# A change to a kernel

A Trainium2 kernel in raw Bass. Each change is traced through the code before it is run; then its result is given, and at the end why.

## The inputs

From the reference program:

~~~python
kernel_name = 'mk_xattn_ffn_d1_seqx_r2_a4c3f5'
~~~

The reference program's inputs, by name, type and shape:

~~~text
x: float32 [16, 256, 512]
ctx_768: float32 [16, 256, 384]
L0_xattn_ln1_g: float32 [512]
L0_xattn_ln1_b: float32 [512]
L0_xattn_ln2_g: float32 [384]
L0_xattn_ln2_b: float32 [384]
L0_xattn_Wq: float32 [512, 512]
L0_xattn_bq: float32 [512]
L0_xattn_Wk: float32 [384, 512]
L0_xattn_bk: float32 [512]
L0_xattn_Wv: float32 [384, 512]
L0_xattn_bv: float32 [512]
L0_xattn_Wo: float32 [512, 512]
L0_xattn_bo: float32 [512]
L0_ffn_fast_b: float32 [16, 16]
L0_ffn_w_fc: float32 [2048, 512]
L0_ffn_w_proj: float32 [512, 2048]
L0_ffn_u: float32 [2048, 16]
L0_ffn_v: float32 [16, 512]
L0_ffn_gate: float32 []
~~~

## The kernel

This version passes the check below. Parts that the changes do not touch are left out, as marked.

~~~python
from contextlib import ExitStack
import concourse.bass as bass
from concourse import mybir
P = 128
ALU = mybir.AluOpType
ACT = mybir.ActivationFunctionType
F32 = mybir.dt.float32
F32R = mybir.dt.float32r
BF16 = mybir.dt.bfloat16
AX_X = mybir.AxisListType.X
HI, LO = 0, 1
EPS = 1e-5
TILES = 4
TOK = TILES * P
# ... lines 15 to 17 left out
NFF = 16
ATTENTION = ([("n1T", t) for t in range(4)] + [("n2T", t) for t in range(4)]
# ... lines 20 to 46 left out
def bank_before(b, unit):
    seq, bank = unit_list(b), bank_of(b, unit)
    for u in reversed(seq[:seq.index(unit)]):
        if bank_of(b, u) == bank:
            return b, u
    if isinstance(b, int) and b < 0:
        return None
    for u in reversed(unit_list(b - 1)):
# ... lines 55 to 62 stand in the diff
}
assert [s for h in sorted(PLACED) for s in PLACED[h] if isinstance(s, tuple)] == ATTENTION
def body_steps(attention, leftover):
    out = [("x", 0), "nX2", ("x", 1), "nX3"]
    if leftover:
        out += [("down-", NFF - 2)]
    out += [("x", 2), ("x", 3)]
    if leftover:
        out += [("down-", NFF - 1)]
# ... lines 72 to 81 stand in the diff
            out += [("down", j - 2)]
        out += PLACED.get(2 * j + 1, []) if attention else []
# ... lines 84 to 109 stand in the diff
    DC = ctx_768.shape[2]
    E = Wq.shape[1]
    HID = w_fc.shape[0]
    RK = fast_b.shape[0]
    KD, KC, KE = D // P, DC // P, E // P
    NG = NB * S // TOK
    assert S == 256 and D == 512 and E == 512 and HID == NFF * P and RK == 16 and NG == 8
    SM = float(E) ** -0.5
    x_in = x.rearrange("(g c) (p t) d -> g p c (t d)", c=2, t=2)
    ctx_in = ctx_768.rearrange("(g c) (p t) d -> g p c (t d)", c=2, t=2)
    out_v = out.rearrange("(g c) (p t) d -> g c p (t d)", c=2, t=2)
    with ExitStack() as stack:
        def sb(name, shape, dt=F32, where=stack):
            return where.enter_context(nc.sbuf_tensor(name, shape, dt))
        def sem(name):
            return stack.enter_context(nc.semaphore(name))
        fcT = sb("fcT", [P, KD, HID], F32R)
        projT = sb("projT", [P, NFF, D], F32R)
        M = sb("M", [P, 2, KD, DC], F32R)
        Wvo = sb("Wvo", [P, 2, KC, D], F32R)
        uT = sb("uT", [P, HID], F32R)
        FB = sb("FB", [P, KD, P], F32R)
        ident = sb("ident", [P, P])
        identb = sb("identb", [P, P], BF16)
        sprow = sb("sprow", [P, D])
        crow = sb("crow", [P, D])
# ... lines 136 to 142 stand in the diff
        urs = sb("urs", [P, NFF])
        g1c = sb("g1c", [P, KD])
        b1c = sb("b1c", [P, KD])
        g2c = sb("g2c", [P, KC])
        b2c = sb("b2c", [P, KC])
        bqc = sb("bqc", [P, KE])
        bvc = sb("bvc", [P, KE])
        bqp = sb("bqp", [P, KE])
        bvp = sb("bvp", [P, KE])
        gatec = sb("gatec", [P, 1])
# ... lines 153 to 167 left out
        ctxb = sb("ctxb", [P, TILES, DC])
        xb = sb("xb", [P, TILES, D])
        pbuf = sb("pbuf", [P, TILES, S])
        nrm = sb("nrm", [P, 2, D])
        tstack = sb("tstack", [P, TOK], F32R)
        x2a = sb("x2a", [P, TILES, D])
        yb = pbuf[:, :, :].rearrange("p (y h) s -> p y (h s)", y=2)
        setup = ExitStack()
        wring = sb("wring", [P, 2, 4, D], F32, setup)
# ... lines 177 to 194 stand in the diff
        n1T = sb("n1T", [P, 2, KD, TOK], F32R)
        n2T = sb("n2T", [P, 2, KC, TOK], F32R)
        tT = sb("tT", [P, 2, KC, TOK], F32R)
        pT = sb("pT", [P, 2, 2, 2, S], F32R)
        rbuf = sb("rbuf", [P, 2, TOK])
        x2b = sb("x2b", [P, TILES, D])
# ... lines 201 to 211 stand in the diff
        stored = sem("stored")
        const_ready = sem("const_ready")
        job_full = sem("job_full")
        job_act = sem("job_act")
        job_dve = sem("job_dve")
        own = sem("dve_chain")
        pool_own = sem("pool_chain")
        abs_done = sem("abs_done")
# ... lines 220 to 226 stand in the diff
        diag_made = sem("diag_made")
        sprow_full = sem("sprow_full")
        unit_full = sem("unit_full")
        unit_act = sem("unit_act")
        unit_dve = sem("unit_dve")
        var_made = sem("var_made")
        rstd_made = sem("rstd_made")
        n1_made = sem("n1_made")
        n2_made = sem("n2_made")
        xn_made = sem("xn_made")
        res_made = sem("residual_made")
        up_full = sem("up_full")
        relu_made = sem("relu_made")
        square_made = sem("square_made")
        sqhi_made = sem("square_hi_made")
        sqlo_made = sem("square_lo_made")
# ... lines 243 to 253 stand in the diff
                return ("act",) if n % 2 == 0 else ("dve",)
            return ("act", "dve") if kind in ("M", "wvo", "fb") else ("dve",)
        def job_count(n, engine):
            return sum(engine in job_engines(i) for i in range(n + 1))
        def job_read(e, n):
            last = job_engines(n)[-1]
            e.wait_ge(job_act if last == "act" else job_dve, job_count(n, last))
        PIECES = 2 * NFF
        bodies = dict(attention=True, leftover=True)
        def run_bodies(e, steps):
            steps(-1, prologue_steps())
            steps(0, body_steps(True, False))
            with e.Fori(0, (NG - 2) // 2) as pair:
                for odd in (1, 0):
# ... lines 268 to 281 stand in the diff
                sp.dma_start(wring[:, g % 2, :, :], src).then_inc(ring_in[g % 2], 16)
            def load_next(b):
                sp.wait_ge(n1_made, 4 * (b + 2))
                sp.wait_ge(res_made, 4 * (b + 2))
                sp.dma_start(xb[:, :, :].rearrange("p (c t) d -> p c (t d)", c=2), x_in[b + 2]).then_inc(x_in_s, 16)
                sp.wait_ge(unit_full, n_full(b, ("n2T", 3)))
                sp.dma_start(ctxb[:, :, :].rearrange("p (c t) d -> p c (t d)", c=2), ctx_in[b + 2]).then_inc(ctx_in_s, 16)
            def store(g, tiles_of):
                for c in range(2):
                    sp.wait_ge(y_added, 4 * g + 2 * c + 2)
# ... lines 292 to 305 stand in the diff
                    store(2 * pair + 1 - odd, 1 - odd)
                    load_next(2 * pair + 2 - odd)
            store(4, 0)
            load_next(5)
            store(5, 1)
            store(6, 0)
            store(7, 1)
            sp.wait_ge(stored, 32 * NG)
        @block.gpsimd
        def _(pool):
# ... lines 316 to 323 left out
            def steps(b, todo, odd=None):
                g = b + 1
                par = 0 if isinstance(b, int) and b < 0 else (odd + 1) % 2 if odd is not None else (b + 1) % 2
                for st in todo:
                    roots = {"xstats": (0, xrs[:, :]), "cstats": (1, crs[:, :])}
# ... lines 329 to 331 left out
                        pool.wait_ge(var_made, NROOT * g + n + 1)
                        nc.gpsimd.tensor_tensor(var, var, mhalf[:, 0:var.shape[1]], ALU.pow).then_inc(rstd_made, 1)
# ... lines 334 to 340 stand in the diff
                            pool.wait_ge(stored, 32 * b)
                        for t in range(TILES):
# ... lines 343 to 350 left out
            for t in range(TILES):
                pool.wait_ge(y_made, 4 * (NG - 1) + t + 1)
# ... lines 353 to 371 stand in the diff
                                         ACT.Copy).then_inc(job_act, 1)
                elif kind == "wkT":
                    nc.scalar.activation(WkT[:, :, c * P:(c + 1) * P], bank[:, :].rearrange("p (k n) -> p k n", k=KE),
                                         ACT.Copy).then_inc(job_act, 1)
                elif kind == "wvT":
# ... lines 377 to 383 stand in the diff
                    nc.scalar.activation(Wvo[:, HI, c, :], bank[:, :], ACT.Copy, scale=g2c[:, c:c + 1]
                                         ).then_inc(job_act, 1)
                elif kind == "fb":
                    nc.scalar.activation(FB[:, :, 0:64], bank[:, 0:KD * 64].rearrange("p (k n) -> p k n", k=KD),
                                         ACT.Copy).then_inc(job_act, 1)
            def unit(b, un):
# ... lines 390 to 403 left out
                if kind == "x":
                    if isinstance(b, int) and b == 0 and t == 0:
                        act.wait_ge(tern_made, PIECES)
                    nc.scalar.activation(xnT[:, HI, :, cols], wide, ACT.Copy).then_inc(unit_act, 1)
                elif kind == "L":
                    nc.scalar.activation(tstack[:, :], bank[:, :], ACT.Copy).then_inc(unit_act, 1)
                elif kind == "n1T":
                    nc.scalar.activation(n1T[:, HI, :, cols], wide, ACT.Copy).then_inc(unit_act, 1)
                elif kind == "n2T":
                    nc.scalar.activation(n2T[:, HI, :, cols], wide[:, 0:KC, :], ACT.Copy).then_inc(unit_act, 1)
# ... lines 414 to 416 left out
                elif kind == "v":
                    nc.scalar.activation(vo[:, HI, t, :], bank[:, :], ACT.Copy).then_inc(unit_act, 1)
                elif kind == "pT":
                    nc.scalar.activation(pT[:, HI, t, :, :], bank[:, :].rearrange("p (j q) -> p j q", j=2),
                                         ACT.Copy).then_inc(unit_act, 1)
            def steps(b, todo, odd=None):
                for st in todo:
# ... lines 424 to 428 left out
                    elif kind == "up":
                        act.wait_ge(up_full, NFF * b + j + 1)
                        if not (isinstance(b, int) and b == 0 and j < 2):
                            act.wait_ge(sqlo_made, NFF * b + j - 1)
                        nc.scalar.activation(rbuf[:, j % 2, :], banks[f"H{j % 2}"][:, :], ACT.Relu,
                                             scale=scf[:, j:j + 1]).then_inc(relu_made, 1)
                    elif kind == "hi":
                        act.wait_ge(square_made, NFF * b + j + 1)
                        if not (isinstance(b, int) and b == 0 and j < 2):
# ... lines 438 to 443 stand in the diff
                            if 4 * j + i >= 2:
# ... lines 445 to 459 stand in the diff
                                             ).then_inc(ut_stored, 1)
            run_bodies(act, steps)
        @block.vector
        def _(dve):
            OWN_PRO, OWN_BODY = [None], [None]
            chain = {"base": 0, "n": 0}
            def link(ins):
                chain["n"] += 1
                ins.then_inc(own, 1)
                dve.wait_ge(own, chain["base"] + chain["n"])
# ... lines 470 to 481 stand in the diff
                    nc.vector.tensor_copy(WqT[:, :, c * P:(c + 1) * P], wide).then_inc(job_dve, 1)
                elif kind == "wkT":
                    nc.vector.tensor_copy(WkT[:, :, c * P:(c + 1) * P], wide).then_inc(job_dve, 1)
# ... lines 485 to 490 stand in the diff
                    link(nc.vector.tensor_tensor(bvp[:, :], bank[:, 0:KE], bvc[:, :], ALU.add))
                    for k in range(KE):
                        last = nc.vector.tensor_scalar(bvrep[:, k, :], ones[:, :], bvp[:, k:k + 1], None, ALU.mult)
                    last.then_inc(job_dve, 1)
                elif kind == "M":
                    dve.wait_ge(job_act, job_count(n, "act"))
                    nc.vector.scalar_tensor_tensor(out=M[:, LO, c, :], in0=bank[:, 0:DC], scalar=g1c[:, c:c + 1],
                                                   in1=M[:, HI, c, :], op0=ALU.mult, op1=ALU.subtract
                                                   ).then_inc(job_dve, 1)
                elif kind == "tb":
                    nc.vector.tensor_copy(tbias[:, :], bank[:, 0:KC]).then_inc(job_dve, 1)
                elif kind == "wvo":
                    dve.wait_ge(job_act, job_count(n, "act"))
                    nc.vector.scalar_tensor_tensor(out=Wvo[:, LO, c, :], in0=bank[:, :], scalar=g2c[:, c:c + 1],
                                                   in1=Wvo[:, HI, c, :], op0=ALU.mult, op1=ALU.subtract
                                                   ).then_inc(job_dve, 1)
                elif kind == "co":
                    nc.vector.tensor_tensor(crow[:, :], bank[:, :], borow, ALU.add).then_inc(job_dve, 1)
                elif kind == "fb":
# ... lines 510 to 521 stand in the diff
                wide = bank[:, :].rearrange("p (k n) -> p k n", k=4)
                cols = slice(t * P, (t + 1) * P)
                if kind == "s":
                    dve.wait_ge(unit_full, n_full(b, un))
                    link(nc.vector.tensor_reduce(rowmax[:, t:t + 1], bank[:, 0:S], AX_X, ALU.max))
                    nc.vector.tensor_scalar(nmax[:, t:t + 1], rowmax[:, t:t + 1], -SM, None, ALU.mult
# ... lines 528 to 562 left out
                elif kind == "pT":
                    nc.vector.tensor_tensor(pT[:, LO, t, :, :], bank[:, :].rearrange("p (j q) -> p j q", j=2),
                                            pT[:, HI, t, :, :], ALU.subtract).then_inc(unit_dve, 1)
                    link(nc.vector.reciprocal(rinv[:, 2 * t:2 * t + 2], rowsum[:, 2 * t:2 * t + 2]))
            cur = {"par": 0}
            def evacuate(g, t):
                if t == 0:
                    dve.wait_ge(down_full, NFF * (g + 1))
# ... lines 571 to 574 left out
            def steps(b, todo, odd=None):
# ... lines 576 to 586 left out
                    chain["n"] = 0
                for st in todo:
# ... lines 589 to 594 stand in the diff
                            last = nc.vector.bn_stats(xst[:, t, :], xb[:, t, :])
                        link_to_aggr(last)
                        for t in range(TILES):
                            last = nc.vector.bn_aggr(xmv[:, t, :], xst[:, t, :])
                        link(last)
                        nc.vector.tensor_scalar(xrs[:, :], xmv[:, :, 1], 1.0 + EPS, EPS * EPS, ALU.mult, ALU.add
                                                ).then_inc(var_made, 1)
                    elif kind == "cstats":
                        dve.wait_ge(ctx_in_s, 16 * (g + 1))
                        for t in range(TILES):
                            last = nc.vector.bn_stats(cst[:, t, :], ctxb[:, t, :])
                        link_to_aggr(last)
                        for t in range(TILES):
                            last = nc.vector.bn_aggr(cmv[:, t, :], cst[:, t, :])
                        link(last)
                        nc.vector.tensor_scalar(crs[:, :], cmv[:, :, 1], EPS, None, ALU.add).then_inc(var_made, 1)
                    elif kind[:2] == "nx":
                        t = int(kind[2])
                        if t >= 2:
                            dve.wait_ge(unit_full, n_full(b, ("n1T", t - 2)))
# ... lines 615 to 618 left out
                        nc.vector.tensor_scalar(nrm[:, t % 2, :], xb[:, t, :], xmv[:, t, 0:1], xrs[:, t:t + 1],
                                                ALU.subtract, ALU.mult).then_inc(n1_made, 1)
                    elif kind[:2] == "nc":
# ... lines 622 to 624 left out
                        nc.vector.tensor_scalar(ctxb[:, t, :], ctxb[:, t, :], cmv[:, t, 0:1], crs[:, t:t + 1],
                                                ALU.subtract, ALU.mult).then_inc(n2_made, 1)
                    elif kind[:2] == "nX":
# ... lines 628 to 632 left out
                        nc.vector.tensor_scalar(nrm[:, t % 2, :], x2[here][:, t, :], nmv[:, t, 0:1], nrs[:, t:t + 1],
                                                ALU.subtract, ALU.mult).then_inc(xn_made, 1)
# ... lines 635 to 637 left out
                    elif kind == "sq":
                        dve.wait_ge(relu_made, NFF * b + j + 1)
                        nc.vector.tensor_tensor(rbuf[:, j % 2, :], rbuf[:, j % 2, :], rbuf[:, j % 2, :], ALU.mult
                                                ).then_inc(square_made, 1)
                    elif kind == "lo":
                        dve.wait_ge(sqhi_made, NFF * b + j + 1)
                        nc.vector.tensor_tensor(qbuf[:, j % 2, LO, :], rbuf[:, j % 2, :], qbuf[:, j % 2, HI, :],
                                                ALU.subtract).then_inc(sqlo_made, 1)
                    elif kind == "scale":
                        dve.wait_ge(abs_done, 4 * j + 4)
                        if j < 4:
                            sc, n = scf[:, 4 * j:4 * j + 4], 4
                            link(nc.vector.tensor_scalar(sc, asum[:, j, :], 1.0 / D, EPS, ALU.mult, ALU.max))
                        else:
# ... lines 652 to 672 stand in the diff
                                                     urs[:, :].unsqueeze(2).broadcast_to([P, NFF, RK]), ALU.mult))
                        link(nc.vector.tensor_copy(uhi[:, :, :], u_s[:, :, :]))
                        for i in range(4):
                            nc.vector.tensor_copy(unat[:, :, 2 * i, :], uhi[:, :, :])
                            last = nc.vector.tensor_tensor(unat[:, :, 2 * i + 1, :], u_s[:, :, :], uhi[:, :, :],
                                                           ALU.subtract)
                        last.then_inc(unat_made, 1)
                    elif kind == "sprow":
                        dve.wait_ge(ut_full, 4)
                        for t in range(KD):
# ... lines 683 to 689 stand in the diff
            run_bodies(dve, steps)
            for t in range(TILES):
                evacuate(NG - 1, t)
# ... lines 693 to 714 stand in the diff
                                           start=(k == 0), stop=(k == KD - 1))
                elif kind == "bv":
                    for e in range(KE):
                        for k in range(KC):
                            mm = pe.matmul(bank[:, e:e + 1], Wv_s[:, k, e * P:(e + 1) * P], b2c[:, k:k + 1],
                                           start=(k == 0), stop=(k == KC - 1))
# ... lines 721 to 733 left out
                elif kind == "wvo":
                    if c == 0:
                        pe.wait_ge(wo_in, 16)
                        for last in (JOBS.index(("wvT", KC - 2)), JOBS.index(("wvT", KC - 1))):
                            job_read(pe, last)
                    for k in range(KE):
                        mm = pe.matmul(bank[:, :], WvT[:, k, c * P:(c + 1) * P], Wo_s[:, k, :],
                                       start=(k == 0), stop=(k == KE - 1))
                elif kind == "co":
                    job_read(pe, JOBS.index(("bv", 0)))
# ... lines 744 to 754 stand in the diff
                return mm
            THREE = [(HI, HI), (HI, LO), (LO, HI)]
            def unit(b, un):
                kind, t = un
                name = bank_of(b, un)
                bank = banks[name]
                before = bank_before(b, un)
# ... lines 762 to 769 stand in the diff
                    if before[1][0] == "s":
                        pe.wait_ge(unit_act, n_act(*before))
                    else:
                        pe.wait_ge(unit_dve, n_dve(*before))
                if kind in ("x", "n1T", "n2T"):
                    src, made = {"x": (nrm[:, t % 2, :], xn_made), "n1T": (nrm[:, t % 2, :], n1_made),
                                 "n2T": (ctxb[:, t, :], n2_made)}[kind]
                    pe.wait_ge(made, 4 * (b if kind == "x" else b + 1) + t + 1)
# ... lines 778 to 786 stand in the diff
                    c = t // 2
                    if t == 0:
                        pe.wait_ge(unit_dve, n_dve(b, ("t", 2)))
# ... lines 790 to 795 stand in the diff
                    pe.wait_ge(unit_act, n_act(b, ("s", 2 * t + 1)))
                    for j in range(2):
                        for q in range(2):
                            mm = pe.transpose(bank[:, j * S + q * P:j * S + (q + 1) * P],
                                              pbuf[:, 2 * t + q, j * P:(j + 1) * P], ident[:, :])
                elif kind == "a":
                    c, q = t // 2, t % 2
                    pe.wait_ge(unit_dve, max(n_dve(-1, ("v", 2 * c + 1)), n_dve(-1, ("pT", c)))
                               if isinstance(b, int) and b < 0 else n_dve(b, ("pT", c)))
                    mm = products(bank[:, :], [(pT[:, w, c, j, q * P:(q + 1) * P], vo[:, m, 2 * c + j, :])
                                               for j in range(2) for w, m in THREE])
                mm.then_inc(unit_full, 1)
            def down(b, j):
# ... lines 809 to 815 stand in the diff
                    for h in (HI, LO):
                        mm = pe.matmul(banks[f"O{t}"][:, :], qbuf[:, j % 2, h, t * P:(t + 1) * P], projT[:, j, :],
                                       start=(j == 0 and h == HI), stop=(j == NFF - 1 and h == LO))
                mm.then_inc(down_full, 1)
            def steps(b, todo, odd=None):
                for st in todo:
# ... lines 822 to 827 stand in the diff
                        elif j >= 2:
                            pe.wait_ge(relu_made, NFF * b + j - 1)
                        for k in range(KD):
                            for h in (HI, LO):
                                pe.matmul(banks[f"H{j % 2}"][:, :], fcT[:, k, j * P:(j + 1) * P], xnT[:, h, k, :],
# ... lines 833 to 837 left out
                        pe.matmul(banks[f"H{j % 2}"][:, :], uT[:, j * P:(j + 1) * P], tstack[:, :],
# ... lines 839 to 841 left out
                    elif kind == "down-":
                        down(b - 1, j)
# ... lines 844 to 850 stand in the diff
                        mm.then_inc(tern_turned, 1)
# ... lines 852 to 857 stand in the diff
                            mm = pe.transpose(banks[f"H{j % 2}"][:, i * P:(i + 1) * P],
                                              unat[:, 4 * j + i, :, :].rearrange("p i r -> p (i r)"), ident[:, :])
                        mm.then_inc(ut_full, 1)
                    elif kind == "sprow":
                        pe.wait_ge(ut_stored, 4)
                        pe.wait_ge(diag_made, 1)
                        for t in range(KD):
# ... lines 865 to 871 stand in the diff
_INS = ['x', 'ctx_768', 'L0_xattn_ln1_g', 'L0_xattn_ln1_b', 'L0_xattn_ln2_g', 'L0_xattn_ln2_b', 'L0_xattn_Wq',
        'L0_xattn_bq', 'L0_xattn_Wk', 'L0_xattn_bk', 'L0_xattn_Wv', 'L0_xattn_bv', 'L0_xattn_Wo', 'L0_xattn_bo',
        'L0_ffn_fast_b', 'L0_ffn_w_fc', 'L0_ffn_w_proj', 'L0_ffn_u', 'L0_ffn_v', 'L0_ffn_gate']
_OUTS = [((16, 256, 512), 'float32')]
def kernel(**inputs):
# ... lines 877 to 882 left out
    for name in _INS:
        a = _np.ascontiguousarray(inputs[name])
        arrays[f"in_{name}_dram"] = a
        args.append(nc.dram_tensor(f"in_{name}_dram", a.shape, _mybir.dt.from_np(a.dtype), kind="ExternalInput").ap())
    for i, (shape, dtype) in enumerate(_OUTS):
        dt = _mybir.dt.from_np(_np.dtype(dtype))
        args.append(nc.dram_tensor(f"out_{i}_dram", shape, dt, kind="ExternalOutput").ap())
# ... lines 890 to 893 left out
~~~

## The check

Each version is built for the chip and then run in the instruction-level simulator with its race detector on. The run must end, and the outputs must be finite and agree with the reference within bounds. A version can fail by a data race, a semaphore race, a deadlock, NaN or inf, wrong values, a read of memory that it has not written, or a refusal by the build. The simulator fills memory that was never written with NaN and refuses most reads of bytes that still belong to an earlier tile. The race detector takes semaphore waits and drains, with what follows from them, as order. Queue order serves between TensorE's matmuls and transposes, except in the row-tile case below; on another engine it does not order a compute instruction's write after an earlier compute instruction's read, whatever the distance. It also counts as data races, when nothing orders them, two engines on one PSUM bank and 32-partition quadrant, reads included; two matmuls from different row tiles of one tiling mode into one bank and quadrant; and two Pool instructions in which different Q7 cores both read or both write the same 16 partitions, the cores being counted from each operand's start partition. A wait on an engine's compute instruction covers its earlier compute instructions. Most reads of SBUF or PSUM bytes last written under another tensor's name are refused, padding included.

## Change 1, to the kernel above

~~~diff
--- before.py
+++ after.py
@@ -55,8 +55,8 @@
         if bank_of(b - 1, u) == bank:
             return b - 1, u
 PLACED = {
-    0: ["xstats", "nx0"], 1: ["nx1", ("n1T", 0)], 2: [("n1T", 1), "nx2", "cstats"], 3: [("n1T", 2), "nx3", "nc0"],
-    4: [("n1T", 3), "nc1", "nc2"], 5: [("n2T", 0), "nc3"], 6: [("n2T", 1)], 7: [("n2T", 2)], 8: [("n2T", 3)],
+    0: ["cstats", "nx0"], 1: ["nx1", ("n1T", 0)], 2: [("n1T", 1), "nx2", "nc0"], 3: [("n1T", 2), "nx3", "nc1"],
+    4: [("n1T", 3), "nc2"], 5: [("n2T", 0), "nc3"], 6: [("n2T", 1)], 7: [("n2T", 2)], 8: [("n2T", 3), "residual"],
     10: [("t", 0)], 11: [("t", 1)], 12: [("t", 2)], 14: [("s", 0)], 15: [("s", 1)], 16: [("v", 0)],
     17: [("v", 1)], 18: [("pT", 0)], 19: [("s", 2)], 20: [("s", 3)], 21: [("v", 2)], 22: [("v", 3)],
     23: [("a", 0), "nX0"], 24: [("a", 1), "nX1"], 25: [("pT", 1)], 27: [("a", 2)], 28: [("a", 3)],
@@ -72,10 +72,10 @@
     out += [("L", 0)]
     for j in range(NFF):
         out += [("up", j)]
+        if j == 0 and attention:
+            out += ["xstats"]
         if j == 0 and leftover:
             out += ["out"]
-        if j == 0 and attention:
-            out += ["residual", "load"]
         out += PLACED.get(2 * j, []) if attention else []
         out += [("sq", j), ("hi", j)]
         if j >= 2:
@@ -84,26 +84,37 @@
         out += [("lo", j)]
     return out
 def prologue_steps():
-    out = ["xstats", "cstats", "nx0", "nx1", "nc0", "nc1", "nc2", "nc3"]
-    slots = [[u] for u in ATTENTION]
-    for s in slots:
-        if s[0] in (("n1T", 0), ("n1T", 1)):
-            s.append(f"nx{s[0][1] + 2}")
-        if s[0] in (("a", 0), ("a", 1)):
-            s.append(f"nX{s[0][1]}")
-    slots[0].append("residual")
-    slots[8].append("load")
-    pieces = []
+    def jobs(kind, n=1):
+        return [("job", JOBS.index((kind, c))) for c in range(n)]
+    head = jobs("wqT", 4) + ["gainK"] + jobs("wkT", 3) + jobs("bq") + ["xstats"]
+    main = [[jobs("M", 4)[0], "nx0", "nx1"], [jobs("M", 4)[1], "cstats"], [jobs("M", 4)[2], "nc0", "nc1"],
+            [jobs("M", 4)[3], "nc2", "nc3"], jobs("tb")]
+    rest = {("n1T", 0): ["nx2"] + jobs("wvT", 3)[:1], ("n1T", 1): ["nx3"] + jobs("wvT", 3)[1:2],
+            ("n1T", 2): jobs("wvT", 3)[2:], ("n1T", 3): jobs("bv"), ("n2T", 0): jobs("wvo", 3)[:1],
+            ("n2T", 1): jobs("wvo", 3)[1:2], ("n2T", 2): jobs("wvo", 3)[2:], ("n2T", 3): jobs("co"),
+            ("t", 0): jobs("fb"), ("v", 0): ["residual"], ("a", 0): ["nX0"], ("a", 1): ["nX1"]}
+    for u in ATTENTION:
+        main.append([u] + rest.get(u, []))
+    pieces = [("abs", 0), ("scale", 0), ("abs", 1), ("sign", 0)]
     for g in range(8):
-        pieces += [("abs", g), ("scale", g)] + [("piece", 4 * g + i) for i in range(4)]
+        for i in range(4):
+            j = 4 * g + i
+            if i == 3 and g < 7:
+                pieces += [("scale", g + 1)]
+            pieces += [("sign", j + 1)] * (j < 31) + [("piece", j)] + [("store", j - 1)] * (j > 0)
+        if g < 6:
+            pieces += [("abs", g + 2)]
         if g == 4:
             pieces += ["uprep"] + [("ut", i) for i in range(4)]
-    done = 0
-    for n, s in enumerate(slots):
-        want = len(pieces) * (n + 1) // len(slots)
+    out, done = head, 0
+    for n, s in enumerate(main):
+        want = len(pieces) * (n + 1) // len(main)
         out += s + pieces[done:want]
         done = want
-    return out + ["sprow"]
+    return out + [("store", 31), "sprow"]
+JOBS = ([("wqT", c) for c in range(4)] + [("wkT", c) for c in range(3)] + [("bq", 0)]
+        + [("M", c) for c in range(4)] + [("tb", 0)] + [("wvT", c) for c in range(3)] + [("bv", 0)]
+        + [("wvo", c) for c in range(3)] + [("co", 0), ("fb", 0)])
 def mk_xattn_ffn(nc, x, ctx_768, ln1_g, ln1_b, ln2_g, ln2_b, Wq, bq, Wk, bk, Wv, bv, Wo, bo,
                  fast_b, w_fc, w_proj, u, v, gate, out):
     NB, S, D = x.shape
@@ -136,7 +147,6 @@
         tbias = sb("tbias", [P, KC])
         scf = sb("scf", [P, NFF])
         half = sb("half", [P, 2, 4])
-        nhalf = sb("nhalf", [P, 2, 4])
         spc = sb("spc", [P, KD])
         asum = sb("asum", [P, 8, 4])
         psum4 = sb("psum4", [P, 4])
@@ -177,18 +187,20 @@
         Wq_s = sb("Wq_s", [P, KD, E], F32, setup)
         Wk_s = sb("Wk_s", [P, KC, E], F32, setup)
         WqT = sb("WqT", [P, KE, D], F32, setup)
+        WkT = sb("WkT", [P, KE, DC], F32, setup)
         Wv_s = sb("Wv_s", [P, KC, E], F32, setup)
-        WkT = sb("WkT", [P, KE, DC], F32, setup)
+        WvT = sb("WvT", [P, KE, DC], F32, setup)
         Wo_s = sb("Wo_s", [P, KE, D], F32, setup)
-        WvT = sb("WvT", [P, KE, DC], F32, setup)
         tern = sb("tern", [P, 4, D], BF16, setup)
         unat = sb("unat", [P, NFF, 8, RK], F32, setup)
         ones = sb("ones", [P, P], F32, setup)
         bvrep = sb("bvrep", [P, KE, P], F32, setup)
-        below = sb("below", [P, 2, D], BF16, setup)
+        signs = sb("signs", [P, 2, D], BF16, setup)
         absj = sb("absj", [P, 2, D], BF16, setup)
         u_s = sb("u_s", [P, NFF, RK], F32, setup)
         fbT4 = sb("fbT4", [RK, 4, RK], F32, setup)
+        borow_t = sb("borow", [P, D], F32, setup)
+        borow = borow_t[:, :]
         uhi = sb("uhi", [P, NFF, RK], F32R, setup)
         setup.close()
         xnT = sb("xnT", [P, 2, KD, TOK], F32R)
@@ -201,11 +213,13 @@
         qbuf = sb("qbuf", [P, 2, 2, TOK], F32R)
         vo = n1T
         x2 = [x2a, x2b]
-        v_s = nrm[0:RK, 0, :]
-        borow = nrm[:, 1, :]
+        v_s = pbuf[0:RK, 0:2, :].rearrange("p a b -> p (a b)")
         banks = {n: stack.enter_context(nc.psum_tensor(n, [P, 512], F32))
                  for n in ("G0", "G1", "H0", "H1", "O0", "O1", "O2", "O3")}
-        params_in = sem("params_in")
+        gains_in, biases_in, lowrank_in = sem("gains_in"), sem("biases_in"), sem("lowrank_in")
+        gained = sem("Wk_gained")
+        signs_made = sem("signs_made")
+        sprow_made = sem("sprow_made")
         wq_in, wk_in, wv_in, wo_in = sem("wq_in"), sem("wk_in"), sem("wv_in"), sem("wo_in")
         x_in_s, ctx_in_s = sem("x_loaded"), sem("ctx_loaded")
         ring_in = [sem("ring_in0"), sem("ring_in1")]
@@ -220,7 +234,7 @@
         scales_made = sem("scales_made")
         tern_made = sem("tern_made")
         tern_turned = sem("tern_turned")
-        tern_stored = sem("tern_stored")
+        even_stored, odd_stored = sem("even_pieces_stored"), sem("odd_pieces_stored")
         unat_made = sem("unat_made")
         ut_full = sem("ut_full")
         ut_stored = sem("ut_stored")
@@ -243,11 +257,6 @@
         down_full = sem("down_full")
         y_made = sem("y_made")
         y_added = sem("y_added")
-        JOBS = ([("wqT", c) for c in range(KD)] + [("wkT", c) for c in range(KC)]
-                + [("wvT", c) for c in range(KC)] + [("bq", 0), ("bv", 0)]
-                + [("M", c) for c in range(KD)] + [("tb", 0)] + [("wvo", c) for c in range(KC)]
-                + [("co", 0), ("fb", 0)])
-        JBANK = ["O0", "O1", "O2", "O3", "H0", "H1"]
         def job_engines(n):
             kind = JOBS[n][0]
             if kind in ("wqT", "wkT", "wvT"):
@@ -268,14 +277,18 @@
                     steps(2 * pair + 2 - odd, body_steps(True, True), (odd + 1) % 2 if False else odd)
             steps(NG - 1, body_steps(False, True))
         block = stack.enter_context(nc.Block())
+        def piece_place(j):
+            if j < NFF:
+                return fcT[:, :, j * P:(j + 1) * P]
+            t, q = (j - NFF) // 4, (j - NFF) % 4
+            return projT[:, 4 * q:4 * q + 4, t * P:(t + 1) * P]
+        def piece_bank(j):
+            return banks[f"O{j % 4}"][:, 0:256].bitcast(BF16).rearrange("p (k n) -> p k n", k=4)
         @block.sync
         def _(sp):
             sp.dma_start(Wq_s[:, :, :], Wq.rearrange("(c p) e -> p c e", p=P)).then_inc(wq_in, 16)
             sp.dma_start(Wk_s[:, :, :], Wk.rearrange("(c p) e -> p c e", p=P)).then_inc(wk_in, 16)
             sp.dma_start(xb[:, :, :].rearrange("p (c t) d -> p c (t d)", c=2), x_in[0]).then_inc(x_in_s, 16)
-            sp.dma_start(ctxb[:, :, :].rearrange("p (c t) d -> p c (t d)", c=2), ctx_in[0]).then_inc(ctx_in_s, 16)
-            sp.dma_start(Wv_s[:, :, :], Wv.rearrange("(c p) e -> p c e", p=P)).then_inc(wv_in, 16)
-            sp.dma_start(Wo_s[:, :, :], Wo.rearrange("(c p) e -> p c e", p=P)).then_inc(wo_in, 16)
             def ring_load(g):
                 src = (w_fc.rearrange("(g c p) d -> g p c d", c=4, p=P)[g] if g < 4
                        else w_proj.rearrange("(t p) (c d) -> t p c d", p=P, d=D)[g - 4])
@@ -292,14 +305,14 @@
                     sp.dma_start(out_v[g, c], x2[tiles_of][:, 2 * c:2 * c + 2, :].rearrange("p t d -> p (t d)")
                                  ).then_inc(stored, 16)
             ring_load(0)
+            sp.dma_start(ctxb[:, :, :].rearrange("p (c t) d -> p c (t d)", c=2), ctx_in[0]).then_inc(ctx_in_s, 16)
+            sp.dma_start(Wv_s[:, :, :], Wv.rearrange("(c p) e -> p c e", p=P)).then_inc(wv_in, 16)
+            sp.dma_start(Wo_s[:, :, :], Wo.rearrange("(c p) e -> p c e", p=P)).then_inc(wo_in, 16)
             ring_load(1)
-            for g in range(2, 5):
+            for g in range(2, 8):
                 sp.wait_ge(tern_made, 4 * (g - 1))
                 ring_load(g)
             load_next(-1)
-            for g in range(5, 8):
-                sp.wait_ge(tern_made, 4 * (g - 1))
-                ring_load(g)
             load_next(0)
             with sp.Fori(0, 2) as pair:
                 for odd in (1, 0):
@@ -334,7 +347,7 @@
                     elif st == "residual":
                         pool.wait_ge(x_in_s, 16 * (g + 1))
                         if isinstance(b, int) and b < 0:
-                            pool.wait_ge(job_dve, job_count(len(JOBS) - 1, "dve"))
+                            pool.wait_ge(job_dve, job_count(JOBS.index(("co", 0)), "dve"))
                         elif isinstance(b, int) and b == 0:
                             pool.wait_ge(ut_full, 4)
                         else:
@@ -353,19 +366,27 @@
                 nc.gpsimd.tensor_tensor(x2[1][:, t, :], x2[1][:, t, :], yb[:, t % 2, :], ALU.add).then_inc(y_added, 1)
         @block.scalar
         def _(act):
-            small = [(g1c, ln1_g), (b1c, ln1_b), (g2c, ln2_g), (b2c, ln2_b), (bqc, bq), (bvc, bv)]
-            for dst, src in small:
-                act.dma_start(dst[:, :], src.rearrange("(c p) -> p c", p=P), allow_slow_non_contiguous=True).then_inc(params_in, 16)
-            act.dma_start(gatec[:, :], gate.partition_broadcast(P)).then_inc(params_in, 16)
-            act.dma_start(borow, bo.partition_broadcast(P)).then_inc(params_in, 16)
-            act.dma_start(v_s, v).then_inc(params_in, 16)
+            def columns(dst, src, to):
+                act.dma_start(dst[:, :], src.rearrange("(c p) -> p c", p=P), allow_slow_non_contiguous=True
+                              ).then_inc(to, 16)
+            columns(g2c, ln2_g, gains_in)
+            columns(g1c, ln1_g, gains_in)
+            columns(b1c, ln1_b, biases_in)
+            columns(bqc, bq, biases_in)
+            columns(b2c, ln2_b, biases_in)
+            columns(bvc, bv, biases_in)
+            act.dma_start(borow, bo.partition_broadcast(P)).then_inc(biases_in, 16)
+            act.dma_start(gatec[:, :], gate.partition_broadcast(P)).then_inc(lowrank_in, 16)
+            act.dma_start(v_s, v).then_inc(lowrank_in, 16)
             for i in range(4):
-                act.dma_start(fbT4[:, i, :], fast_b.rearrange("r s -> s r"), allow_slow_non_contiguous=True).then_inc(params_in, 16)
-            act.dma_start(u_s[:, :, :], u.rearrange("(c p) r -> p c r", p=P)).then_inc(params_in, 16)
-            for n, (kind, c) in enumerate(JOBS):
+                act.dma_start(fbT4[:, i, :], fast_b.rearrange("r s -> s r"), allow_slow_non_contiguous=True
+                              ).then_inc(lowrank_in, 16)
+            act.dma_start(u_s[:, :, :], u.rearrange("(c p) r -> p c r", p=P)).then_inc(lowrank_in, 16)
+            def job(n):
+                kind, c = JOBS[n]
                 if "act" not in job_engines(n):
-                    continue
-                bank = banks[JBANK[n % 6]]
+                    return
+                bank = banks[f"H{n % 2}"]
                 act.wait_ge(job_full, n + 1)
                 if kind == "wqT":
                     nc.scalar.activation(WqT[:, :, c * P:(c + 1) * P], bank[:, :].rearrange("p (k n) -> p k n", k=KE),
@@ -377,7 +398,7 @@
                     nc.scalar.activation(WvT[:, :, c * P:(c + 1) * P], bank[:, :].rearrange("p (k n) -> p k n", k=KE),
                                          ACT.Copy).then_inc(job_act, 1)
                 elif kind == "M":
-                    act.wait_ge(params_in, 16 * 14)
+                    act.wait_ge(gains_in, 32)
                     nc.scalar.activation(M[:, HI, c, :], bank[:, 0:DC], ACT.Copy, scale=g1c[:, c:c + 1]
                                          ).then_inc(job_act, 1)
                 elif kind == "wvo":
@@ -438,6 +459,8 @@
                             act.wait_ge(down_full, NFF * b + j - 1)
                         nc.scalar.activation(qbuf[:, j % 2, HI, :], rbuf[:, j % 2, :], ACT.Copy
                                              ).then_inc(sqhi_made, 1)
+                    elif kind == "job":
+                        job(j)
                     elif kind == "abs":
                         act.wait_ge(ring_in[j % 2], 16 * (j // 2 + 1))
                         for i in range(4):
@@ -445,15 +468,17 @@
                                 act.wait_ge(abs_done, 4 * j + i - 1)
                             nc.scalar.activation(absj[:, i % 2, :], wring[:, j % 2, i, :], ACT.Abs,
                                                  accum_out=asum[:, j, i:i + 1]).then_inc(abs_done, 1)
-                    elif kind == "piece":
+                    elif kind == "sign":
+                        gr, i = j // 4, j % 4
+                        at = i if gr < 4 else 0
+                        act.wait_ge(scales_made, gr + 1)
+                        if j >= 2:
+                            act.wait_ge(tern_made, j - 1)
+                        nc.scalar.activation(signs[:, j % 2, :], wring[:, gr % 2, i, :], ACT.Sign,
+                                             bias=half[:, gr % 2, at:at + 1]).then_inc(signs_made, 1)
+                    elif kind == "store" and j % 2 == 0:
                         act.wait_ge(tern_turned, j + 1)
-                        ps = banks[f"O{j % 4}"][:, 0:256].bitcast(BF16).rearrange("p (k n) -> p k n", k=4)
-                        if j < NFF:
-                            dst = fcT[:, :, j * P:(j + 1) * P]
-                        else:
-                            t, q = (j - NFF) // 4, (j - NFF) % 4
-                            dst = projT[:, 4 * q:4 * q + 4, t * P:(t + 1) * P]
-                        nc.scalar.activation(dst, ps, ACT.Copy).then_inc(tern_stored, 1)
+                        nc.scalar.activation(piece_place(j), piece_bank(j), ACT.Copy).then_inc(even_stored, 1)
                     elif kind == "ut":
                         act.wait_ge(ut_full, j + 1)
                         nc.scalar.activation(uT[:, j * 512:(j + 1) * 512], banks[f"H{j % 2}"][:, :], ACT.Copy
@@ -470,12 +495,11 @@
             def link_to_aggr(ins):
                 link(ins)
                 nc.vector.memset(spare[:, :], 0.0)
-            for n, (kind, c) in enumerate(JOBS):
+            def job(n):
+                kind, c = JOBS[n]
                 if "dve" not in job_engines(n):
-                    continue
-                bank = banks[JBANK[n % 6]]
-                if n == 1:
-                    pass
+                    return
+                bank = banks[f"H{n % 2}"]
                 dve.wait_ge(job_full, n + 1)
                 wide = bank[:, :].rearrange("p (k n) -> p k n", k=KE)
                 if kind == "wqT":
@@ -485,6 +509,7 @@
                 elif kind == "wvT":
                     nc.vector.tensor_copy(WvT[:, :, c * P:(c + 1) * P], wide).then_inc(job_dve, 1)
                 elif kind == "bq":
+                    dve.wait_ge(biases_in, 16 * 5)
                     nc.vector.tensor_tensor(bqp[:, :], bank[:, 0:KE], bqc[:, :], ALU.add).then_inc(job_dve, 1)
                 elif kind == "bv":
                     dve.wait_ge(const_ready, 2)
@@ -510,12 +535,6 @@
                     dve.wait_ge(job_act, job_count(n, "act"))
                     nc.vector.tensor_tensor(FB[:, :, 64:128], bank[:, 0:KD * 64].rearrange("p (k n) -> p k n", k=KD),
                                             FB[:, :, 0:64], ALU.subtract).then_inc(job_dve, 1)
-                if n == 3:
-                    dve.wait_ge(params_in, 16 * 14)
-                    dve.wait_ge(wk_in, 16)
-                    for k in range(KC):
-                        last = nc.vector.tensor_scalar(Wk_s[:, k, :], Wk_s[:, k, :], g2c[:, k:k + 1], None, ALU.mult)
-                    last.then_inc(scales_made, 1)
             def unit(b, un):
                 kind, t = un
                 bank = banks[bank_of(b, un)]
@@ -589,6 +608,15 @@
                     kind, j = st if isinstance(st, tuple) else (st, None)
                     if kind in ("x", "L", "n1T", "n2T", "t", "s", "v", "pT", "a"):
                         unit(b, st)
+                    elif kind == "job":
+                        job(j)
+                    elif kind == "gainK":
+                        dve.wait_ge(gains_in, 32)
+                        dve.wait_ge(wk_in, 16)
+                        for k in range(KC):
+                            last = nc.vector.tensor_scalar(Wk_s[:, k, :], Wk_s[:, k, :], g2c[:, k:k + 1], None,
+                                                           ALU.mult)
+                        last.then_inc(gained, 1)
                     elif kind == "xstats":
                         dve.wait_ge(x_in_s, 16 * (g + 1))
                         for t in range(TILES):
@@ -652,21 +680,24 @@
                             sc, n = spc[:, j - 4:j - 3], 1
                             link(nc.vector.tensor_reduce(psum4[:, j - 4:j - 3], asum[:, j, :], AX_X, ALU.add))
                             link(nc.vector.tensor_scalar(sc, psum4[:, j - 4:j - 3], 1.0 / HID, EPS, ALU.mult, ALU.max))
-                        link(nc.vector.tensor_scalar(half[:, j % 2, 0:n], sc, 0.5, None, ALU.mult))
-                        link(nc.vector.tensor_scalar(nhalf[:, j % 2, 0:n], sc, -0.5, None, ALU.mult))
+                        nc.vector.tensor_scalar(half[:, j % 2, 0:n], sc, 0.5, None, ALU.mult
+                                                ).then_inc(scales_made, 1)
+                        dve.wait_ge(scales_made, j + 1)
                     elif kind == "piece":
                         gr, i = j // 4, j % 4
                         at = i if gr < 4 else 0
                         w = wring[:, gr % 2, i, :]
                         if j >= 4:
                             dve.wait_ge(tern_turned, j - 3)
-                        if j >= 2:
-                            dve.wait_ge(tern_made, j - 1)
-                        link(nc.vector.tensor_scalar(below[:, j % 2, :], w, nhalf[:, gr % 2, at:at + 1], None, ALU.is_lt))
+                        dve.wait_ge(signs_made, j + 1)
                         nc.vector.scalar_tensor_tensor(out=tern[:, i, :], in0=w, scalar=half[:, gr % 2, at:at + 1],
-                                                       in1=below[:, j % 2, :], op0=ALU.is_gt, op1=ALU.subtract
+                                                       in1=signs[:, j % 2, :], op0=ALU.is_gt, op1=ALU.min
                                                        ).then_inc(tern_made, 1)
+                    elif kind == "store" and j % 2 == 1:
+                        dve.wait_ge(tern_turned, j + 1)
+                        nc.vector.tensor_copy(piece_place(j), piece_bank(j)).then_inc(odd_stored, 1)
                     elif kind == "uprep":
+                        dve.wait_ge(lowrank_in, 16 * 7)
                         link(nc.vector.reciprocal(urs[:, :], scf[:, :]))
                         link(nc.vector.tensor_scalar(urs[:, :], urs[:, :], gatec[:, 0:1], None, ALU.mult))
                         link(nc.vector.tensor_tensor(u_s[:, :, :], u_s[:, :, :],
@@ -683,7 +714,8 @@
                             last = nc.vector.tensor_scalar(bvrep[:, t, :], ident[:, :], spc[:, t:t + 1], None, ALU.mult)
                         last.then_inc(diag_made, 1)
                         dve.wait_ge(sprow_full, 1)
-                        link(nc.vector.tensor_copy(sprow[:, :], banks["H0"][:, :]))
+                        nc.vector.tensor_copy(sprow[:, :], banks["H0"][:, :]).then_inc(sprow_made, 1)
+                        dve.wait_ge(sprow_made, 1)
                 if not first and not (isinstance(b, int) and b == NG - 1):
                     assert chain["n"] == PER_BODY, chain["n"]
             PER_BODY = 2 + 2 + 4 + 8 + 2
@@ -693,22 +725,23 @@
         @block.tensor
         def _(pe):
             pe.wait_ge(const_ready, 2)
-            for n, (kind, c) in enumerate(JOBS):
-                bank = banks[JBANK[n % 6]]
-                if n >= 6:
-                    job_read(pe, n - 6)
+            def job(n):
+                kind, c = JOBS[n]
+                bank = banks[f"H{n % 2}"]
+                if n >= 2:
+                    job_read(pe, n - 2)
                 if kind in ("wqT", "wkT", "wvT"):
                     if kind == "wqT":
                         pe.wait_ge(wq_in, 16)
                     elif kind == "wkT":
-                        pe.wait_ge(scales_made, 1)
+                        pe.wait_ge(gained, 1)
                     else:
                         pe.wait_ge(wv_in, 16)
                     w = {"wqT": Wq_s, "wkT": Wk_s, "wvT": Wv_s}[kind]
                     for k in range(KE):
                         mm = pe.transpose(bank[:, k * P:(k + 1) * P], w[:, c, k * P:(k + 1) * P], ident[:, :])
                 elif kind == "bq":
-                    pe.wait_ge(params_in, 16 * 14)
+                    pe.wait_ge(biases_in, 16 * 5)
                     for e in range(KE):
                         for k in range(KD):
                             mm = pe.matmul(bank[:, e:e + 1], Wq_s[:, k, e * P:(e + 1) * P], b1c[:, k:k + 1],
@@ -744,11 +777,11 @@
                     for k in range(KE):
                         mm = pe.matmul(bank[:, :], bvrep[:, k, :], Wo_s[:, k, :], start=(k == 0), stop=(k == KE - 1))
                 elif kind == "fb":
+                    pe.wait_ge(lowrank_in, 16 * 7)
                     for k in range(KD):
                         mm = pe.matmul(bank[:, k * 64:(k + 1) * 64], v_s[:, k * P:(k + 1) * P],
                                        fbT4[:, :, :].rearrange("s i r -> s (i r)"), start=True, stop=True)
                 mm.then_inc(job_full, 1)
-            pe.wait_ge(job_dve, job_count(len(JOBS) - 1, "dve"))
             def products(bank, pairs):
                 for i, (w, m) in enumerate(pairs):
                     mm = pe.matmul(bank, w, m, start=(i == 0), stop=(i == len(pairs) - 1))
@@ -762,8 +795,7 @@
                 cols = slice(t * P, (t + 1) * P)
                 if un in (("x", 2), ("x", 3)):
                     if isinstance(b, int) and b == 0:
-                        pe.wait_ge(tern_stored, PIECES)
-                        pe.wait_ge(own, sprow_read[0])
+                        pe.wait_ge(sprow_made, 1)
                     else:
                         pe.wait_ge(relu_made, NFF * (b - 1) + NFF - 1 + (t == 3))
                 elif before:
@@ -778,9 +810,13 @@
                     for k in range(KC if kind == "n2T" else KD):
                         mm = pe.transpose(bank[:, k * P:(k + 1) * P], src[:, k * P:(k + 1) * P], ident[:, :])
                 elif kind == "L":
+                    if isinstance(b, int) and b == 0:
+                        job_read(pe, JOBS.index(("fb", 0)))
                     pe.wait_ge(unit_dve, n_dve(b, ("x", 3)))
                     mm = products(bank[:, :], [(FB[:, k, :], xnT[:, h, k, :]) for k in range(KD) for h in (HI, LO)])
                 elif kind == "t":
+                    if isinstance(b, int) and b < 0 and t == 0:
+                        job_read(pe, JOBS.index(("M", KD - 1)))
                     pe.wait_ge(unit_dve, n_dve(b, ("n1T", 3)))
                     mm = products(bank[:, :], [(M[:, w, k, cols], n1T[:, m, k, :]) for k in range(KD) for w, m in THREE])
                 elif kind == "s":
@@ -790,6 +826,8 @@
                     mm = products(bank[:, 0:S], [(tT[:, w, k, cols], n2T[:, m, k, c * S:(c + 1) * S])
                                                  for k in range(KC) for w, m in THREE])
                 elif kind == "v":
+                    if isinstance(b, int) and b < 0 and t == 0:
+                        job_read(pe, JOBS.index(("wvo", KC - 1)))
                     mm = products(bank[:, :], [(n2T[:, w, k, cols], Wvo[:, m, k, :]) for k in range(KC)
                                                for w, m in THREE])
                 elif kind == "pT":
@@ -809,7 +847,8 @@
                 pe.wait_ge(sqlo_made, NFF * b + j + 1)
                 if j == 0:
                     if isinstance(b, int) and b == 0:
-                        pe.wait_ge(tern_stored, PIECES)
+                        pe.wait_ge(even_stored, PIECES // 2)
+                        pe.wait_ge(odd_stored, PIECES // 2)
                     else:
                         pe.wait_ge(y_made, 4 * b)
                 for t in range(TILES):
@@ -822,6 +861,8 @@
                     kind, j = st if isinstance(st, tuple) else (st, None)
                     if kind in ("x", "L", "n1T", "n2T", "t", "s", "v", "pT", "a"):
                         unit(b, st)
+                    elif kind == "job":
+                        job(j)
                     elif kind == "up":
                         if j == 0:
                             pe.wait_ge(unit_dve, n_dve(b, ("x", 3)))
@@ -844,7 +885,7 @@
                     elif kind == "piece":
                         pe.wait_ge(tern_made, j + 1)
                         if j >= 4:
-                            pe.wait_ge(tern_stored, j - 3)
+                            pe.wait_ge(odd_stored if j % 2 else even_stored, (j - 4) // 2 + 1)
                         ps = banks[f"O{j % 4}"][:, 0:256].bitcast(BF16)
                         for k in range(4):
                             mm = pe.transpose(ps[:, k * P:(k + 1) * P], tern[:, j % 4, k * P:(k + 1) * P], identb[:, :])
@@ -852,6 +893,8 @@
                     elif kind == "ut":
                         if j == 0:
                             pe.wait_ge(unat_made, 1)
+                            for last in (len(JOBS) - 2, len(JOBS) - 1):
+                                job_read(pe, last)
                         if j >= 2:
                             pe.wait_ge(ut_stored, j - 1)
                         for i in range(4):
@@ -865,7 +908,6 @@
                             mm = pe.matmul(banks["H0"][:, t * P:(t + 1) * P], ones[:, :], bvrep[:, t, :],
                                            start=True, stop=True)
                         mm.then_inc(sprow_full, 1)
-            sprow_read = [1 + (2 + 2 + 4 + 8 + 2) + 4 * 3 + 4 * 4 + 32 + 4 + 1]
             run_bodies(pe, steps)
             for j in (NFF - 2, NFF - 1):
                 down(NG - 1, j)
~~~

### Trace

1. Hunks in order.
- PLACED/body_steps: "xstats" moves ahead of "out", "cstats" to slot 0, "residual" to slot 8; "load" goes.
- prologue_steps: jobs, signs and stores join one list; JOBS becomes global, with M and tb before wvT.
- SBUF: `nhalf` goes; WkT/Wv_s/WvT/Wo_s are reordered; `below` becomes `signs`; borow gets its own tensor; `v_s` moves from nrm to pbuf.
- Semaphores: params_in splits in three; gained, signs_made, sprow_made, even_stored and odd_stored are new.
- SP: load order.
- Pool: the residual wait names co.
- ACT/DVE/PE: jobs on H0/H1 inside steps; Sign pieces; stores split by parity; the PE waits follow.

2. DMA counts. gains_in: g2c, g1c = 32. biases_in: b1c, bqc, b2c, bvc, borow = 80 = `16 * 5`. lowrank_in: gatec, v_s, four fbT4, u_s = 112 = `16 * 7`. Every wait is for the full total. Closed.

3. Ternary arithmetic. Sign(w+half) is 1, 0 or -1; `op0=ALU.is_gt, op1=ALU.min` gives min(1,1)=1 for large w, min(0,1)=0 in the middle, min(0,-1)=-1 below. At w=-half it gives 0. This matches the old is_gt minus is_lt. Bias is a [P,1] pointer, which ScalarE accepts. Closed.

4. Piece pipeline. sign j waits `tern_made, j - 1`, so piece j-2 has read signs[j%2]. Piece j waits `signs_made, j + 1` and `tern_turned, j - 3`, freeing tern[j%4]. PE piece 4 waits even_stored 1 (piece 0); piece 5 odd_stored 1; piece 31 odd_stored 14 (piece 27). Each is the store from that same O bank. ACT reads O0/O2 and DVE O1/O3, so the two readers never share a bank.
Cycle? At j the list is sign j+1, piece j, store j-1; sign j+1 needs pieces through j-1, and PE piece j needs store j-4. All lie earlier. For g=0, i=3: scale 1, sign 4, piece 3, store 2; scale 1 needs abs 1, listed before sign 0. abs g+2 needs ring load g+2, which needs tern_made 4(g+1), all earlier pieces. Last: sign 31, piece 30, store 29, piece 31, store 30, then store 31. No cycle.

5. Is half[(g+1)%2] overwritten while group g-1 reads it? The ACT signs of g-1 precede abs(g+1), which scale(g+1) waits for through abs_done. DVE's own pieces of g-1 precede `link(...)` on the sc write, whose wait covers earlier DVE work. The half write is then waited through scales_made. Closed.

6. Overlay, bytes from the setup base. New: wring 0-16384, Wq_s -24576, Wk_s -30720, WqT -38912, WkT -45056, Wv_s -51200, WvT -57344, Wo_s -65536, tern -69632, unat -77824, ones -78336, bvrep -80384, signs -82432, absj -84480, u_s -85504, fbT4 -85760, borow -87808, uhi -88832. Over it: xnT 0-16384, n1T -32768, n2T -45056, tT -57344, pT -65536, rbuf -69632, x2b -77824, qbuf -86016.
n1T and n2T cover Wq_s, Wk_s, WqT, WkT; their last readers (M, tb) precede ("n1T",0) on PE, and the evacuations wait for unit_full, which covers earlier PE work. tT covers Wv_s and WvT, last read by bv at n1T 3 and wvo at n2T 2, before ("t",0). pT covers Wo_s, read by co at n2T 3. The old order would have put WvT under pT and Wo_s under tT; the swap suits the new schedule. rbuf, x2b and qbuf wait on up_full, `ut_full, 4` or later; ACT's first x in body 0 waits `tern_made, PIECES`, covering signs and wring.

7. Space. The setup top rises 2048 to 88832. Large tensors before it: fcT 32768, projT 32768, M 12288, Wvo 12288, uT 8192, FB 2048, ident 512, identb 256, sprow 2048, crow 2048, ctxb 6144, xb 8192, pbuf 4096, nrm 4096, tstack 2048, x2a 8192 = 137984. Sum 226816. Visible small columns add about 456, total 227272 against 229376 active. Some small tensors are left out, so the exact total cannot be formed; about 2 KiB remains for statistics columns and whatever is reserved, plausibly enough. The earlier version already exceeded 208 KiB, so that figure is not its bound.

8. Jobs on H0/H1. Job n waits job_read(n-2), the last reader of that bank. For M, DVE is last and itself waits job_act. Does ut meet a job not yet issued? The pieces list has 116 entries, main 30 slots. ut 0 is entry 74; slot 18 ends at 116*19//30=73, slot 19 at 77, so ut starts in slot 19. fb sits with ("t",0), slot 13. `job_read(pe, last)` for co and fb is satisfiable, and it guards H0 and H1.

9. The removed `pe.wait_ge(job_dve, ...)` after all jobs. M: t 0 waits M3. tbias: t 0 names only M3, but job 14 (wvT 1) waited for job 12 (tb) earlier on PE, so unit_full carries it to ACT. Wvo: v 0 waits wvo 2. FB: L in body 0 waits fb. crow: residual waits through co. The waits inside the M and tb jobs are left out.

10. v_s in pbuf: fb reads it in slot 13; ACT writes pbuf at "s" only after its own `job_full` wait for fb. The name is pbuf at both write and read. Closed.

11. Does "up" in body 0 read fcT without a stored wait? x 2 now waits only `sprow_made, 1`. PE had already waited for even pieces through 26 and odd through 27 in its piece steps; fcT is pieces 0-15. down waits 16+16 for projT and the O banks. H0 is covered by sprow_made; H1 by `ut_stored, 4` in sprow. Closed.

12. sprow: DVE rewrites bvrep after `ut_full, 4`, which covers co's reads.

13. Body order. var_made still goes xstats, cstats, then the "a" units on DVE and Pool. Body b's xstats needs x of group b+1, from load_next(b-1), which needs res_made 4(b+1), given by body b-1. Body 1: load_next(0) precedes store(0), so xstats does not wait on its own "out". Residual in body 1 waits stored 32; store(0) needs y_added from "out", earlier on Pool. load_next(-1), now after ring_load(7), needs prologue work only. The link count per body is unchanged; the lines that set the chain's base are left out.

14. No fault found. The riskiest new access is PE's read of fcT in body 0 without a full stored wait; `pe.wait_ge(odd_stored if j % 2 else even_stored, (j - 4) // 2 + 1)` closes it. The overlay closes with the new setup order. Residual doubt lies in omitted lines and the thin space margin. The forecast is a pass.

Verdict before the run: it passes the check (chance of passing: 82 in 100).

### Result

The version passed the check.

## Why change 1 passed

A near version failed with a data race:

~~~text
RaceCondition: Single-core race (core 0)
WRITE(nrm) without proper synchronization with prior op WRITE(nrm) that updates lowrank_in to 32, but this WRITE only waited on lowrank_in >= 0. The prior op is SDMA packets on HWDGE queue of Activation (qActDynamicHW) engines 0,1,2,3,4,5,6,7,8,9,10,11,12,13,14,15 (#8 on engine 0).
Prior Instruction I-393 : ACT DMACopy out=[dt.float32@nrm_set:[[1024, 16], [1, 512]]] in=[dt.float32@in_L0_ffn_v_dram_set:[[512, 16], [1, 512]]] queue=qActDynamicHW mode=Copy oob_is_err=True cce_op=AluOpType.bypass single_packet=False ant_dge_precooked=True  update:S[lowrank_in]+=16
[cut]
~~~

From that version to this one (the hunks that bear on the fault; 2 others are left out):

~~~diff
--- before.py
+++ after.py
@@ -90,8 +90,8 @@
     main = [[jobs("M", 4)[0], "nx0", "nx1"], [jobs("M", 4)[1], "cstats"], [jobs("M", 4)[2], "nc0", "nc1"],
             [jobs("M", 4)[3], "nc2", "nc3"], jobs("tb")]
-    rest = {("n1T", 0): ["nx2"], ("n1T", 1): ["nx3"], ("n2T", 1): jobs("wvT", 3)[:1],
-            ("n2T", 2): jobs("wvT", 3)[1:2], ("n2T", 3): jobs("wvT", 3)[2:], ("t", 0): jobs("bv"),
-            ("t", 2): jobs("wvo", 3)[:1], ("s", 0): jobs("wvo", 3)[1:2], ("s", 1): jobs("wvo", 3)[2:],
-            ("v", 0): jobs("co") + ["residual"], ("pT", 0): jobs("fb"), ("a", 0): ["nX0"], ("a", 1): ["nX1"]}
+    rest = {("n1T", 0): ["nx2"] + jobs("wvT", 3)[:1], ("n1T", 1): ["nx3"] + jobs("wvT", 3)[1:2],
+            ("n1T", 2): jobs("wvT", 3)[2:], ("n1T", 3): jobs("bv"), ("n2T", 0): jobs("wvo", 3)[:1],
+            ("n2T", 1): jobs("wvo", 3)[1:2], ("n2T", 2): jobs("wvo", 3)[2:], ("n2T", 3): jobs("co"),
+            ("t", 0): jobs("fb"), ("v", 0): ["residual"], ("a", 0): ["nX0"], ("a", 1): ["nX1"]}
     for u in ATTENTION:
         main.append([u] + rest.get(u, []))
@@ -200,4 +200,6 @@
         u_s = sb("u_s", [P, NFF, RK], F32, setup)
         fbT4 = sb("fbT4", [RK, 4, RK], F32, setup)
+        borow_t = sb("borow", [P, D], F32, setup)
+        borow = borow_t[:, :]
         uhi = sb("uhi", [P, NFF, RK], F32R, setup)
         setup.close()
@@ -212,6 +214,5 @@
         vo = n1T
         x2 = [x2a, x2b]
-        v_s = nrm[0:RK, 0, :]
-        borow = nrm[:, 1, :]
+        v_s = pbuf[0:RK, 0:2, :].rearrange("p a b -> p (a b)")
         banks = {n: stack.enter_context(nc.psum_tensor(n, [P, 512], F32))
                  for n in ("G0", "G1", "H0", "H1", "O0", "O1", "O2", "O3")}
~~~

The easiest place to break is the DMA landing spot of `v`. ACT issues `act.dma_start(v_s, v)` with `lowrank_in`, and the jobs now run among attention units.

The near version kept `v_s = nrm[0:RK, 0, :]`. Its message names the v DMA, I-393, and a later write of nrm that "only waited on lowrank_in >= 0". The second instruction is cut; it is likely DVE's "nx0" normalisation into `nrm[:, t % 2, :]`, which waits for no `lowrank_in`. The deciding rule is the message's: a write needs a wait ordering it after the DMA's write.

Before the change, DVE's `dve.wait_ge(params_in, 16 * 14)` and all jobs, `fb` included, came before the first nrm write.

Here `v_s = pbuf[0:RK, 0:2, :]` takes the DMA out of nrm. `pe.wait_ge(lowrank_in, 16 * 7)` precedes the fb matmuls, placed at ("t", 0). ACT's fb job waits `job_full, n + 1`, and its softmax units follow, so pbuf is free before "s" fills it (that write is left out).

The near `borow = nrm[:, 1, :]` had a related weakness: "nx1" would overwrite it before `co` at ("v", 0) read it (not run). The separate `borow_t` removes that.

On a chip. No chip run of this version is shown, and a pass in the simulator leaves that open.

The trace in hindsight. The forecast was right. Step 10 decided it: fb reads v_s in slot 13 and ACT's `job_full` wait precedes the "s" write of pbuf. It did not say what the move out of nrm prevents, and step 14 called the fcT read riskiest instead.

Recounted: 116 piece entries, 30 slots, fb at slot 13, setup top 88832, sum 226816, small columns 456, waits of 32, 80 and 112.

Steps 7, 9, 10 and 13 lean on left-out lines: small tensors, waits inside M and tb, the "s" write, the chain's base. The result settles the space doubt and, for the simulator only, the ordering ones.

To carry over. When setup jobs are interleaved with main work, find for each DMA-filled buffer borrowed from a working tensor the first later write of that tensor, and check that it is ordered after both the DMA's full count and the last job that reads it.
